# A change to a kernel

A Trainium2 kernel in raw Bass. Each change is traced through the code before it is run; then its result is given, and at the end why.

## The inputs

From the reference program:

~~~python
kernel_name = 'mk_xattn_ffn_d1_seqx_r8_8507f4'
~~~

The reference program's inputs, by name, type and shape:

~~~text
x: float32 [128, 64, 128]
ctx_1024: float32 [128, 64, 128]
L0_xattn_ig_kernel: float32 [384, 4]
L0_xattn_ig_bias: float32 [4]
L0_xattn_fg_kernel: float32 [384, 4]
L0_xattn_fg_bias: float32 [4]
L0_xattn_outnorm_weight: float32 [4, 32]
L0_ffn_ln_gamma: float32 [128]
L0_ffn_ln_beta: float32 [128]
L0_ffn_abel_w: float32 [128, 128]
L0_ffn_abel_b: float32 [128]
L0_ffn_moe_gate_w: float32 [128, 8]
L0_ffn_moe_gate_b: float32 [8]
L0_ffn_ew1: float32 [8, 128, 256]
L0_ffn_eb1: float32 [8, 256]
L0_ffn_ew2: float32 [8, 256, 128]
L0_ffn_eb2: float32 [8, 128]
L0_ffn_gens: float32 [3, 128, 128]
L0_ffn_gc_w: float32 [256, 1]
L0_ffn_gc_b: float32 [1]
~~~

## The kernel

This version passes the check below. Parts that the changes do not touch are left out, as marked.

~~~python
from contextlib import ExitStack
import concourse.bass as bass
from concourse import mybir
F32 = mybir.dt.float32
F32R = mybir.dt.float32r
BF16 = mybir.dt.bfloat16
ALU = mybir.AluOpType
ACT = mybir.ActivationFunctionType
AX_X = mybir.AxisListType.X
P = 128
S = 64
D = 128
NH = 4
DH = D // NH
SEQ = 8
C = 4
T = C * P
# ... lines 18 to 24 stand in the diff
EPS_HEAD = 1e-6
EPS_DEN = 1e-6
QK_SCALE = DH ** -0.5
NEG = -1e30
HALVINGS = 7
DEGREE = 8
NROT = 3
VECTOR_QUERY, VECTOR_ATTEND, VECTOR_NORM, VECTOR_ROUTE, VECTOR_MIX = 4, 5, 14, 14, 1
POOL_ATTEND, POOL_NORM, POOL_MIX = 1, 1, 1
POOL_EYES, POOL_XBD, POOL_STEPS = 3, 4, 16
JOBS, BIAS_JOB = 9, 5
def job_of(e):
    return e + (e > 4)
def job_bank(par, job):
    return 2 + (JOBS * par + job) % 2
class Links:
    def __init__(self, eng, sem, per_tile, tile):
        self.eng, self.sem, self.per_tile, self.base, self.n = eng, sem, per_tile, tile * per_tile, 0
# ... lines 43 to 48 left out
def after(eng, sem, value):
    if not isinstance(value, int) or value > 0:
        eng.wait_ge(sem, value)
def build(nc, x, ctx_in, ig_w, ig_b, fg_w, fg_b, onorm_w, ln_g, ln_b, abel_w, abel_b, mg_w, mg_b,
# ... lines 53 to 57 left out
    with ExitStack() as stack:
        def sb(name, shape, dt=F32):
            return stack.enter_context(nc.sbuf_tensor(name, shape, dt))
        def sem(name):
            return stack.enter_context(nc.semaphore(name))
        pa = stack.enter_context(nc.psum_tensor("pa", [P, 4, 512], F32))
        pb = stack.enter_context(nc.psum_tensor("pb", [P, 4, 512], F32))
# ... lines 65 to 76 left out
        w2r = sb("w2r", [P, E * HF, D])
# ... lines 78 to 80 left out
        b2t = sb("b2t", [P, C, E])
        b2m = sb("b2m", [32, C])
        b2b = sb("b2b", [32, C, D])
        b2p = sb("b2p", [96, C, D], F32R)
# ... lines 85 to 102 left out
        rot = sb("rot", [P, 2, D])
# ... lines 104 to 119 left out
        gt = sb("gt", [P, 2 * NH, C])
        gT = sb("gT", [32, P])
# ... lines 122 to 175 left out
        wr = sb("wr", [P, 2, C, E])
# ... lines 177 to 194 left out
        s_w1l = sem("s_w1l")
        s_w1 = sem("s_w1")
        s_w2 = sem("s_w2")
        s_gens = sem("s_gens")
        s_pool = sem("s_pool")
        s_setup_v = sem("s_setup_v")
        s_ready_v = sem("s_ready_v")
        s_gat_ps = sem("s_gat_ps")
        s_exp_ps = sem("s_exp_ps")
        s_exp_t = sem("s_exp_t")
        s_exp_u = sem("s_exp_u")
        s_rot_ps = sem("s_rot_ps")
        s_rot = sem("s_rot")
        s_w2_ps = sem("s_w2_ps")
        s_w2t = sem("s_w2t")
        s_w2r = sem("s_w2r")
# ... lines 211 to 216 stand in the diff
        s_v_attend = sem("s_v_attend")
        s_v_route = sem("s_v_route")
        s_v_norm = sem("s_v_norm")
        s_v_mix = sem("s_v_mix")
        s_g_attend = sem("s_g_attend")
        s_g_norm = sem("s_g_norm")
        s_g_mix = sem("s_g_mix")
        s_xvar = sem("s_xvar")
        s_xrstd = sem("s_xrstd")
        s_xq = sem("s_xq")
        s_xqT_ps = sem("s_xqT_ps")
        s_xqT = sem("s_xqT")
        s_cT_ps = sem("s_cT_ps")
        s_cT = sem("s_cT")
        s_xbd = sem("s_xbd")
        s_vbd = sem("s_vbd")
        s_g_ps = sem("s_g_ps")
        s_gt = sem("s_gt")
        s_gT_ps = sem("s_gT_ps")
        s_gT = sem("s_gT")
# ... lines 237 to 249 left out
        s_enm = sem("s_enm")
        s_hm = sem("s_hm")
# ... lines 252 to 291 left out
        def _(sp):
# ... lines 293 to 304 left out
            def gate_rows(u):
                sp.wait_ge(s_gT, u + 1)
                for j in range(2):
                    sp.dma_start(gr[:, j, :], gT[16 * j:16 * j + 16, :].rearrange("r (b t) -> r b t", b=2)
                                 ).then_inc(s_gr, 16)
            def decay_rows(u):
                sp.wait_ge(s_gs, u + 1)
                sp.dma_start(el[0:2 * NH].bitcast(F32), gs[:, :].bitcast(F32)).then_inc(s_erow, 16)
                for b in range(2):
                    sp.dma_start(er[2 * NH + b:EL_ROWS:2].bitcast(F32), ms[b::2, :].bitcast(F32)
                                 ).then_inc(s_erow, 16)
# ... lines 316 to 345 left out
            decay_rows(0)
            gate_rows(1)
            def body(t, par, stored=True):
                load(t + 2, par)
                decay_rows(t + 1)
# ... lines 351 to 358 left out
            decay_rows(TILES - 1)
# ... lines 360 to 364 left out
        def _(pool):
# ... lines 366 to 414 left out
            def values_split(u, par, link):
                pool.wait_ge(s_c[par], 32 * (u - par) + 64)
                after(pool, s_pv, u)
# ... lines 418 to 437 left out
            def base_sum(u, par):
                after(pool, s_db, u - 1)
# ... lines 440 to 446 left out
            def gate_abel(t, par):
                after(pool, s_zz, t)
# ... lines 449 to 458 left out
            def body(t, par, attend=True, norm=True, experts=True, mix=True):
                other = 1 - par
                link_a = Links(pool, s_g_attend, POOL_ATTEND, t + 2)
                link_n = Links(pool, s_g_norm, POOL_NORM, t + 1)
                link_m = Links(pool, s_g_mix, POOL_MIX, t - 1)
                if attend:
# ... lines 465 to 470 left out
                if attend:
                    values_split(t + 2, par, link_a)
# ... lines 473 to 478 left out
                if experts:
                    gate_abel(t, par)
                for stage, link in ((attend, link_a), (norm, link_n), (mix, link_m)):
# ... lines 482 to 501 left out
            body(TILES - 2, 0, attend=False)
            body(TILES - 1, 1, attend=False, norm=False)
# ... lines 504 to 507 left out
        def _(act):
            a = nc.scalar
            def gelu(t, e):
                for f in range(HF):
# ... lines 512 to 514 left out
                    else:
                        after(act, s_y_ps, JOBS * (t - 1) + job_of(e + 6) + 1)
                    a.activation(hT[:, e % 2, f, :], pb[:, f, :], ACT.Gelu, bias=b1[:, e, f:f + 1]).then_inc(s_h, 1)
            def gelu_abel(t, par):
                act.wait_ge(s_abp, t + 1)
                after(act, s_db, t - 1)
                a.activation(ab[:, par], abp[:, :, :], ACT.Gelu).then_inc(s_ab, 1)
            def query_t(u):
                act.wait_ge(s_xqT_ps, u + 1)
                after(act, s_g_ps, u)
                for q in range(2):
                    ins = a.activation(xqT[:, 256 * q:256 * q + 256].rearrange("d (g b s) -> d b g s", g=2, b=2),
                                       pa[:, 0, 256 * q:256 * q + 256].rearrange("d (b g s) -> d b g s", b=2, g=2),
                                       ACT.Copy)
                ins.then_inc(s_xqT, 1)
            def query_heads(u):
                act.wait_ge(s_xqT, u + 1)
                after(act, s_qk, 2 * u)
                for h in range(NH):
                    rows = slice(DH * h, DH * h + DH)
# ... lines 535 to 540 stand in the diff
            def log_sigmoid(u):
                act.wait_ge(s_gr, 32 * u + 32)
                a.activation(fabs[:, :], gr[:, 1, :], ACT.Abs).then_inc(s_fabs, 1)
                act.wait_ge(s_fabs, u + 1)
                a.activation(fexp[:, :], fabs[:, :], ACT.Exp, scale=-1.0).then_inc(s_fexp, 1)
                act.wait_ge(s_fexp, u + 1)
                a.activation(fln[:, :], fexp[:, :], ACT.Ln, bias=1.0).then_inc(s_fln, 1)
            def decay(u):
                act.wait_ge(s_enm_ps, u + 1)
                a.activation(enm[:, :, :].rearrange("p q n -> p (q n)"), pa[:, 2, 0:16], ACT.Exp,
                             scale=-1.0).then_inc(s_enm, 1)
                for n, q in enumerate((1, 0)):
                    act.wait_ge(s_e, 2 * u + n + 1)
                    a.activation(dm[:, 2 * q:2 * q + 2, :].rearrange("p k n -> p (k n)"), pa[:, 2 + q, :],
                                 ACT.Exp).then_inc(s_d, 1)
            def norm_t(u, par):
                act.wait_ge(s_yT_ps, u + 1)
                a.activation(xn[:, par, :], pa[:, 0, :], ACT.Identity, bias=lnb[:, 0:1],
                             scale=lng[:, 0:1]).then_inc(s_xn, 1)
            def route(u):
                act.wait_ge(s_dl, u + 1)
                a.activation(th[:, :], dl[:, :], ACT.Tanh, scale=0.5).then_inc(s_th, 1)
            def mix_gate(t):
                act.wait_ge(s_zs, t + 1)
                a.activation(zt[:, :], zs[:, :], ACT.Tanh, bias=hgcb[:, 0:1], scale=0.5).then_inc(s_zt, 1)
            def exp_square(n):
                act.wait_ge(s_exp_ps, n + 1)
                a.activation(um[:, (n + 1) % 2, :, :].rearrange("p r n -> p (r n)"), pb[:, 1, 0:NROT * P],
                             ACT.Copy).then_inc(s_exp_u, 1)
            def body(t, par, attend=True, norm=True, mix=True, routed=True):
                gelu(t, 0)
                if attend:
                    query_t(t + 2)
# ... lines 574 to 588 stand in the diff
                gelu_abel(t, par)
                gelu(t, 6)
                if attend:
                    decay(t + 2)
                gelu(t, 7)
                if norm:
                    norm_t(t + 1, 1 - par)
            def second_weights(bank, n, dest, done):
                act.wait_ge(s_w2_ps, n + 1)
                a.activation(dest[:, 4 * (n % 4):4 * (n % 4) + 4, :].rearrange("p r n -> p (r n)"), pb[:, bank, :],
                             ACT.Copy).then_inc(done, 1)
# ... lines 600 to 605 stand in the diff
            decay(0)
# ... lines 607 to 612 stand in the diff
            second_weights(2, 2, w2t, s_w2t)
            second_weights(3, 3, w2t, s_w2t)
            log_sigmoid(1)
            exp_square(8)
            exp_square(9)
            act.wait_ge(s_early, N_EARLY)
            norm_t(0, 0)
            exp_square(10)
            exp_square(11)
            decay(1)
            exp_square(12)
            route(0)
# ... lines 625 to 631 stand in the diff
                body(2 * i, 0)
                body(2 * i + 1, 1)
            body(TILES - 2, 0, attend=False)
            body(TILES - 1, 1, attend=False, norm=False)
            mix_gate(TILES - 1)
        @block.vector
        def _(dve):
            v = nc.vector
            g3 = "p r n -> p (r n)"
            steps = 0
            def step(ins):
                nonlocal steps
                steps += 1
                ins.then_inc(s_setup_v, 1)
                dve.wait_ge(s_setup_v, steps)
            def exp_start():
# ... lines 648 to 650 left out
                v.tensor_scalar(gat[:, :, :].rearrange(g3), pb[:, 0, 0:NROT * P], 2.0 ** -HALVINGS, None, ALU.mult)
# ... lines 652 to 656 left out
            def exp_step(n):
                dve.wait_ge(s_exp_ps, n + 1)
                tn = tm[:, (n + 1) % 2, :, :].rearrange(g3)
                un = um[:, (n + 1) % 2, :, :].rearrange(g3)
                k = DEGREE - 1 - n
                if k > 0:
                    v.scalar_tensor_tensor(out=tn, in0=pb[:, 0, 0:NROT * P], scalar=1.0 / k,
                                           in1=eye3[:, :, :].rearrange(g3), op0=ALU.mult,
                                           op1=ALU.add).then_inc(s_exp_t, 1)
                    v.scalar_tensor_tensor(out=un, in0=pb[:, 1, 0:NROT * P], scalar=1.0 / k,
                                           in1=eye3[:, :, :].rearrange(g3), op0=ALU.mult,
                                           op1=ALU.add).then_inc(s_exp_u, 1)
                else:
                    v.tensor_copy(tn, pb[:, 0, 0:NROT * P]).then_inc(s_exp_t, 1)
            def exp_end():
                for n in range(2):
                    dve.wait_ge(s_rot_ps, n + 1)
                    v.tensor_copy(rot[:, n, :], pb[:, 2 + n, 0:D]).then_inc(s_rot, 1)
            def biases_transposed():
                dve.wait_ge(s_b1_ps, 1)
                v.tensor_copy(b1[:, :, :].rearrange("p e f -> p (e f)"), pb[:, 2, 0:E * HF])
# ... lines 678 to 695 stand in the diff
                v.tensor_tensor(wgc[:, :].rearrange("d (j h) -> d j h", j=2), wgr[:, 1], wgr[:, 2],
                                ALU.add).then_inc(s_gates_v, 1)
            def fixed_rows():
                dve.wait_ge(s_pool, POOL_STEPS)
                v.tensor_copy(el[:, :, :, :], elc[:, :, :, :])
                v.tensor_copy(er[:, :, :, :], erc[:, :, :, :])
            def statistics(src, link):
                for c in range(C):
                    ins = v.bn_stats(st[:, c, :], src[:, c, :])
                link(ins)
                v.tensor_tensor(sdif[:, :], st[:, :, 1], st[:, :, 4], ALU.subtract)
                v.tensor_tensor(ssum[:, :], st[:, :, 1], st[:, :, 4], ALU.add)
                link(v.tensor_tensor(ssq[:, :], st[:, :, 2], st[:, :, 5], ALU.add))
                v.tensor_scalar(mean[:, :], ssum[:, :], 0.5, None, ALU.mult)
                link(v.scalar_tensor_tensor(out=sdif[:, :], in0=sdif[:, :], scalar=0.25, in1=sdif[:, :],
                                            op0=ALU.mult, op1=ALU.mult))
                link(v.scalar_tensor_tensor(out=vr[:, :], in0=ssq[:, :], scalar=1.0 / D, in1=sdif[:, :],
                                            op0=ALU.mult, op1=ALU.add))
            def query_stats(u, par, link):
                dve.wait_ge(s_x[par], 8 * (u - par) + 16)
                statistics(xs[:, par], link)
                v.tensor_scalar(var[:, :], vr[:, :], EPS_NORM, None, ALU.add).then_inc(s_xvar, 1)
            def query_norm(u, par):
                dve.wait_ge(s_xrstd, u + 1)
                after(dve, s_xqT_ps, u)
                for c in range(C):
                    ins = v.tensor_scalar(xq[:, c, :], xs[:, par, c, :], mean[:, c:c + 1], rstd[:, c:c + 1],
                                          ALU.subtract, ALU.mult)
                ins.then_inc(s_xq, 1)
            def context_t(u):
                dve.wait_ge(s_cT_ps, u + 1)
                after(dve, s_qk, 2 * u)
# ... lines 728 to 739 stand in the diff
                                            op0=ALU.min, op1=ALU.subtract))
                link(v.tensor_tensor_scan(cum[:, :], ones_row[:, :], lf[:, :], 0.0, ALU.mult, ALU.add))
                link(v.tensor_tensor(av[:, :], gr[:, 0, :], cum[:, :], ALU.subtract))
                link(v.tensor_tensor_scan(mx[:, :], av[:, :], av[:, :], -3.0e38, ALU.max, ALU.max))
                v.tensor_tensor(mld[:, :], cum[:, :], mx[:, :], ALU.add).then_inc(s_mld, 1)
                v.tensor_copy(gs[0:32, :], av[:, :])
                link(v.tensor_scalar(ms[0:32, :], mx[:, :], -1.0, None, ALU.mult))
                v.tensor_tensor(gs[32:64, :], av[:, :], gs[0:32, :].bitcast(F32), ALU.subtract)
                v.scalar_tensor_tensor(out=ms[32:64, :], in0=mx[:, :], scalar=-1.0, in1=ms[0:32, :].bitcast(F32),
                                       op0=ALU.mult, op1=ALU.subtract).then_inc(s_gs, 1)
            def decayed(u):
                after(dve, s_pv, u)
                for n, q in enumerate((1, 0)):
                    dve.wait_ge(s_qk, 2 * u + n + 1)
                    dve.wait_ge(s_d, 2 * u + n + 1)
                    v.scalar_tensor_tensor(out=ct[:, 2 * q:2 * q + 2, :].rearrange("p k n -> p (k n)"),
                                           in0=pa[:, q, :], scalar=QK_SCALE,
                                           in1=dm[:, 2 * q:2 * q + 2, :].rearrange("p k n -> p (k n)"),
                                           op0=ALU.mult, op1=ALU.mult).then_inc(s_ct, 1)
            def heads(u, link):
                dve.wait_ge(s_pv, u + 1)
                dve.wait_ge(s_enm, u + 1)
                hu = pa[:, 2:4, 0:2 * NH * V1].rearrange("p q (n d) -> p q n d", d=V1)
# ... lines 763 to 773 left out
                ins.then_inc(s_hm, 1)
                dve.wait_ge(s_hm, u + 1)
# ... lines 776 to 799 left out
            def norm_apply(u, link):
                dve.wait_ge(s_r2, u + 1)
                link(v.tensor_tensor(rr[:, :], r1[:, :], r2[:, :], ALU.mult))
                after(dve, s_yT_ps, u)
# ... lines 804 to 821 left out
            def first_expert(u, link):
                dve.wait_ge(s_lg_ps, u + 1)
                parts = [(slice(0, 3), pa[:, 1, 0:3 * (D + E)].rearrange("p (c n) -> p c n", c=3), 3),
                         (slice(3, 4), pa[:, 0, 0:D + E].unsqueeze(1), 1)]
# ... lines 826 to 829 left out
                after(dve, s_ab, u)
                for blocks, product, n in parts:
                    ins = v.tensor_tensor(abp[:, blocks, :], product[:, :, 0:D],
                                          bab[:, :].unsqueeze(1).broadcast_to([P, n, D]), ALU.add)
                ins.then_inc(s_abp, 1)
                dve.wait_ge(s_lg, u + 1)
                top_one(lg, k1, o1, m1, link)
            def second_expert(u, link):
                link(v.scalar_tensor_tensor(out=lg2[:, :, :], in0=o1[:, :, :], scalar=-3.0e38, in1=lg[:, :, :],
                                            op0=ALU.mult, op1=ALU.add))
                top_one(lg2, k2, o2, m2, link)
                v.tensor_tensor(dl[:, :], m1[:, :], m2[:, :], ALU.subtract).then_inc(s_dl, 1)
            def expert_weights(u, par, link):
                dve.wait_ge(s_th, u + 1)
                v.tensor_scalar(wa[:, :], th[:, :], 0.5, 0.5, ALU.mult, ALU.add)
                link(v.tensor_scalar(wb[:, :], th[:, :], -0.5, 0.5, ALU.mult, ALU.add))
                v.tensor_tensor(k1[:, :, :], o1[:, :, :], wa[:, :].unsqueeze(2).broadcast_to([P, C, E]), ALU.mult)
                link(v.tensor_tensor(k2[:, :, :], o2[:, :, :], wb[:, :].unsqueeze(2).broadcast_to([P, C, E]),
                                     ALU.mult))
# ... lines 849 to 855 stand in the diff
                v.tensor_tensor(wT[32:64, :], weights, wT[0:32, :].bitcast(F32), ALU.subtract).then_inc(s_wT, 1)
            def second_bias(t, par):
                dve.wait_ge(s_y, JOBS * t + BIAS_JOB)
                dve.wait_ge(s_y_ps, JOBS * t + BIAS_JOB + 1)
                v.tensor_tensor(acc[:, par], pb[:, job_bank(par, BIAS_JOB), :].rearrange("p (c d) -> p c d", c=C),
                                acc[:, par], ALU.add).then_inc(s_y, 1)
            def expert(t, par, e):
                job = job_of(e)
                if e == 0:
                    after(dve, s_db, t - 1)
                    dve.wait_ge(s_w, t + 1)
                else:
                    dve.wait_ge(s_y, JOBS * t + job)
                dve.wait_ge(s_y_ps, JOBS * t + job + 1)
                for c in range(C):
                    product, weight = pb[:, job_bank(par, job), D * c:D * c + D], wr[:, par, c, e:e + 1]
# ... lines 872 to 880 left out
            def mixed(t, par, link):
# ... lines 882 to 884 left out
                after(dve, s_out[par], 8 * (t - par))
# ... lines 886 to 889 left out
            def turn(t, par, attend=True, route=True, experts=True):
                link_q = Links(dve, s_v_query, VECTOR_QUERY, t + 2)
                link_r = Links(dve, s_v_route, VECTOR_ROUTE, t)
                if attend:
# ... lines 894 to 897 left out
                if attend:
                    query_norm(t + 2, par)
                if route:
                    first_expert(t, link_r)
                if experts:
                    expert(t - 1, 1 - par, 6)
                if attend:
                    context_t(t + 2)
                if route:
                    second_expert(t, link_r)
                if experts:
                    expert(t - 1, 1 - par, 7)
                if route:
                    expert_weights(t, par, link_r)
                    link_r.end()
            def main(t, par, attend=True, norm=True, mix=True):
                w, u, other = t + 2, t + 1, 1 - par
# ... lines 915 to 941 stand in the diff
                if norm:
                    norm_apply(u, link_n)
                second_bias(t, par)
                if attend:
                    decayed(w)
                expert(t, par, 5)
                if mix:
                    mixed(t - 1, other, link_m)
                for stage, link in ((attend, link_a), (norm, link_n), (mix, link_m)):
                    if stage:
                        link.end()
            link_a = Links(dve, s_v_attend, VECTOR_ATTEND, 0)
            query_stats(0, 0, Links(dve, s_v_query, VECTOR_QUERY, 0))
            query_norm(0, 0)
# ... lines 956 to 964 stand in the diff
            decay_rows(0, link_a)
            exp_step(3)
            query_stats(1, 1, Links(dve, s_v_query, VECTOR_QUERY, 1))
            query_norm(1, 1)
            decayed(0)
            exp_step(4)
            link_a.end()
            link_a = Links(dve, s_v_attend, VECTOR_ATTEND, 1)
# ... lines 973 to 982 stand in the diff
            norm_stats(0, link_n)
            exp_step(8)
            second_variance(0, link_n)
            decay_rows(1, link_a)
            norm_apply(0, link_n)
            exp_step(9)
            link_r = Links(dve, s_v_route, VECTOR_ROUTE, 0)
            norm_split(0, 0, link_r)
            dve.wait_ge(s_early, N_EARLY)
            v.tensor_scalar(hgcb[:, :], gcb[:, :], 0.5, None, ALU.mult)
            exp_step(10)
            first_expert(0, link_r)
            biases_transposed()
            exp_step(11)
            exp_step(12)
            decayed(1)
            second_expert(0, link_r)
            expert_weights(0, 0, link_r)
            exp_step(13)
# ... lines 1002 to 1006 left out
            link_a.end()
# ... lines 1008 to 1016 left out
            turn(TILES - 2, 0, attend=False)
            main(TILES - 2, 0, attend=False)
            turn(TILES - 1, 1, attend=False)
            main(TILES - 1, 1, attend=False, norm=False)
            turn(TILES, 0, attend=False, route=False)
# ... lines 1022 to 1024 left out
        def _(pe):
            m = nc.tensor
            def exp_start():
                pe.wait_ge(s_gens, 16)
                pe.wait_ge(s_pool, 2)
                for n in range(NROT):
                    ins = m.transpose(pb[:, 0, P * n:P * n + P], ga[:, n, :], ident[:, :])
                ins.then_inc(s_gat_ps, 1)
            def exp_step(n):
                pe.wait_ge(s_exp_t, n + 1)
                pe.wait_ge(s_exp_u, n + 1)
                for r in range(NROT):
                    t_, u_ = tm[:, n % 2, r, :], um[:, n % 2, r, :]
                    squaring = n >= DEGREE - 1
                    m.matmul(pb[:, 0, P * r:P * r + P], u_ if squaring else gat[:, r, :], t_, start=True, stop=True)
                    ins = m.matmul(pb[:, 1, P * r:P * r + P], t_ if squaring else ga[:, r, :], u_,
                                   start=True, stop=True)
                ins.then_inc(s_exp_ps, 1)
            def exp_end():
                fin = EXP_STEPS % 2
                pe.wait_ge(s_b1, 1)
                pe.wait_ge(s_exp_t, EXP_STEPS + 1)
                pe.wait_ge(s_exp_u, EXP_STEPS + 1)
                m.matmul(pb[:, 2, 0:D], um[:, fin, 1, :], tm[:, fin, 2, :], start=True, stop=True).then_inc(s_rot_ps, 1)
                pe.wait_ge(s_rot, 1)
                m.matmul(pb[:, 3, 0:D], um[:, fin, 0, :], rot[:, 0, :], start=True, stop=True).then_inc(s_rot_ps, 1)
            def second_weights_t(half):
                pe.wait_ge(s_w2, 16)
                if half == 1:
                    pe.wait_ge(s_w2t, 2)
                for n in range(E):
                    ins = m.transpose(pb[:, 2 + n // 4, P * (n % 4):P * (n % 4) + P], w2s[:, E * half + n, :],
                                      ident[:, :])
                    if n % 4 == 3:
                        ins.then_inc(s_w2_ps, 1)
            def biases_t():
                pe.wait_ge(s_early, N_EARLY)
                pe.wait_ge(s_w2t, 4)
                m.transpose(pb[:, 2, 0:E * HF], b1row[:, :], ident[0:E * HF, 0:E * HF])
# ... lines 1064 to 1076 stand in the diff
                after(pe, s_abp, u - 1)
                for c in range(C):
                    ins = m.transpose(pa[:, 0, P * c:P * c + P], xq[:, c, :], ident[:, :])
                ins.then_inc(s_xqT_ps, 1)
                pe.wait_ge(s_c[par], 32 * (u - par) + 64)
                for k in range(C):
                    ins = m.transpose(pa[:, 1, P * k:P * k + P], cs[:, par, k, :], ident[:, :])
                ins.then_inc(s_cT_ps, 1)
# ... lines 1085 to 1099 stand in the diff
                for q in (1, 0):
                    for g in range(2):
                        for b in range(2):
                            k = 2 * q + g
                            ins = m.matmul(pa[S * b:S * b + S, q, 256 * g:256 * g + 256],
                                           cT[:, P * k + S * b:P * k + S * b + S],
                                           xbd[:, 4 * q + 2 * b + g, :, :].rearrange("d h s -> d (h s)"),
                                           start=True, stop=True)
                    ins.then_inc(s_qk, 1)
# ... lines 1109 to 1114 stand in the diff
                            ins = m.matmul(pa[S * g:S * g + S, 2, 8 * n:8 * n + 8], mld[:, :], pick[:, n],
                                           start=True, stop=True)
                    ins.then_inc(s_enm_ps, 1)
                    pe.wait_ge(s_erow, 48 * u + 48)
                else:
                    pe.wait_ge(s_enm, u + 1)
                for g in range(2):
                    k = 2 * q + g
                    o = pa[:, 2 + q, 256 * g:256 * g + 256]
                    m.matmul(o, el[:, k].rearrange("r b t -> r (b t)"),
                             er[:, :, k, :], start=True, stop=False)
                    ins = m.matmul(o, ident_b[:, :], causal[:, :, :].rearrange("p h s -> p (h s)"),
                                   start=False, stop=True)
                ins.then_inc(s_e, 1)
            def values(u):
                pe.wait_ge(s_vbd, u + 1)
                for n, q in enumerate((1, 0)):
                    pe.wait_ge(s_ct, 2 * u + n + 1)
                    for g in range(2):
                        k = 2 * q + g
                        for h in range(NH):
                            ins = m.matmul(pa[S * g:S * g + S, 2 + q, 2 * V1 * h:2 * V1 * h + 2 * V1],
                                           ct[:, k, S * h:S * h + S],
                                           vbd[:, k, h].rearrange("p b d -> p (b d)"), start=True, stop=True)
                ins.then_inc(s_pv, 1)
            def norm_t(u):
                pe.wait_ge(s_yh, u + 1)
                for c in range(C):
                    ins = m.transpose(pa[:, 0, P * c:P * c + P], yh[:, c, :], ident[:, :])
                ins.then_inc(s_yT_ps, 1)
            def logits(u, par):
                pe.wait_ge(s_xn, u + 1)
                for c in range(C):
                    bank, col = (1, (D + E) * c) if c < 3 else (0, 0)
# ... lines 1149 to 1159 stand in the diff
                         start=True, stop=True).then_inc(s_y_ps, 1)
            def hidden(t, par, e):
                if e == 0:
                    pe.wait_ge(s_xns, t + 1)
                for f in range(HF):
                    after(pe, s_h, 16 * t + max(0, 2 * e + f - 1))
                    cols = slice(P * f, P * f + P)
                    m.matmul(pb[:, f, :], w1l[:, e, cols], xnh[:, par, :], start=True, stop=False)
                    m.matmul(pb[:, f, :], w1h[:, e, cols], xnl[:, par, :], start=False, stop=False)
                    m.matmul(pb[:, f, :], w1h[:, e, cols], xnh[:, par, :], start=False,
                             stop=True).then_inc(s_h_ps, 1)
            def output(t, par, e):
                job = job_of(e)
                after(pe, s_y, JOBS * t + job - 1)
                pe.wait_ge(s_h, 16 * t + 2 * e + 2)
                for c in range(C):
                    for f in range(HF):
                        ins = m.matmul(pb[:, job_bank(par, job), D * c:D * c + D], hT[:, e % 2, f, P * c:P * c + P],
                                       w2r[:, HF * e + f, :], start=(f == 0), stop=(f == HF - 1))
                ins.then_inc(s_y_ps, 1)
            def body(t, par, attend=True, norm=True, experts=True):
                w, u, other = t + 2, t + 1, 1 - par
                if experts:
                    hidden(t, par, 0)
                if attend:
                    transposes(w, par)
# ... lines 1186 to 1202 stand in the diff
                    scores(w)
                if experts:
                    hidden(t, par, 5)
                    output(t, par, 4)
                    hidden(t, par, 6)
                    second_bias(t, par)
                if attend:
                    exponents(w, 1)
                if experts:
                    output(t, par, 5)
                if attend:
                    exponents(w, 0)
                if experts:
                    hidden(t, par, 7)
                if attend:
                    values(w)
                if norm:
                    norm_t(u)
                if experts:
                    output(t, par, 6)
                if norm:
                    logits(u, other)
                if experts:
                    output(t, par, 7)
# ... lines 1227 to 1235 stand in the diff
            exp_step(2)
            second_weights_t(0)
            exp_step(3)
            pe.wait_ge(s_pool, POOL_STEPS)
            exponents(0, 1)
            exponents(0, 0)
# ... lines 1242 to 1249 stand in the diff
            exp_step(7)
            exp_step(8)
            exp_step(9)
            pe.wait_ge(s_xbd, 2)
            norm_t(0)
            exp_step(10)
            pe.wait_ge(s_early, N_EARLY)
            logits(0, 0)
            pe.wait_ge(s_abp, 1)
            scores(1)
            biases_t()
            exp_step(11)
            exponents(1, 1)
            exp_step(12)
            exponents(1, 0)
            exp_step(13)
# ... lines 1266 to 1272 stand in the diff
            body(1, 1)
            with pe.Fori(1, TILES // 2 - 1) as i:
                body(2 * i, 0)
                body(2 * i + 1, 1)
            body(TILES - 2, 0, attend=False)
            body(TILES - 1, 1, attend=False, norm=False)
_INS = ['x', 'ctx_1024', 'L0_xattn_ig_kernel', 'L0_xattn_ig_bias', 'L0_xattn_fg_kernel', 'L0_xattn_fg_bias',
        'L0_xattn_outnorm_weight', 'L0_ffn_ln_gamma', 'L0_ffn_ln_beta', 'L0_ffn_abel_w', 'L0_ffn_abel_b',
        'L0_ffn_moe_gate_w', 'L0_ffn_moe_gate_b', 'L0_ffn_ew1', 'L0_ffn_eb1', 'L0_ffn_ew2', 'L0_ffn_eb2',
        'L0_ffn_gens', 'L0_ffn_gc_w', 'L0_ffn_gc_b']
def kernel(**inputs):
    import numpy as _np
    import concourse.bacc as _bacc
    from concourse import mybir as _mybir
    from concourse.bass_utils import run_bass_kernel_spmd as _run
    nc = _bacc.Bacc("TRN2", target_bir_lowering=False, num_devices=1)
# ... lines 1289 to 1298 left out
~~~

## The check

Each version is built for the chip and then run in the instruction-level simulator with its race detector on. The run must end, and the outputs must be finite and agree with the reference within bounds. A version can fail by a data race, a semaphore race, a deadlock, NaN or inf, wrong values, a read of memory that it has not written, or a refusal by the build. The simulator fills memory that was never written with NaN and refuses most reads of bytes that still belong to an earlier tile.

## Change 1, to the kernel above

~~~diff
--- before.py
+++ after.py
@@ -18,7 +18,8 @@
 E = 8
 HID = 256
 HF = HID // P
-WT_COL = 512 - P
+G_COL = 272
+ROW_COL = 512 - P
 EL_ROWS = 2 * NH + 4
 V1 = DH + 1
 EPS_NORM = 1e-5
@@ -211,6 +212,8 @@
         s_b1_ps = sem("s_b1_ps")
         s_b1 = sem("s_b1")
         s_b2b = sem("s_b2b")
+        s_b2h = sem("s_b2h")
+        s_b2l = sem("s_b2l")
         s_x = [sem("s_x0"), sem("s_x1")]
         s_c = [sem("s_c0"), sem("s_c1")]
         s_v_query = sem("s_v_query")
@@ -535,6 +538,9 @@
                     ins = a.activation(xbd[rows, :, h, :], pa[rows, 0, :].rearrange("d (b s) -> d b s", b=SEQ),
                                        ACT.Copy)
                 ins.then_inc(s_xbd, 1)
+            def gates_out(u):
+                act.wait_ge(s_gT_ps, u + 1)
+                a.activation(gT[:, :], pa[0:32, 3, ROW_COL:ROW_COL + P], ACT.Copy).then_inc(s_gT, 1)
             def head_squares(u):
                 act.wait_ge(s_hc, u + 1)
                 a.activation(hsq[:, :, :], hc[:, :, :], ACT.Square).then_inc(s_hsq, 1)
@@ -574,15 +580,17 @@
                 if routed:
                     route(t)
                 gelu(t, 1)
+                if attend:
+                    gates_out(t + 2)
                 gelu(t, 2)
                 if norm:
                     head_squares(t + 1)
                 if attend:
                     query_heads(t + 2)
                 gelu(t, 3)
+                if attend:
+                    log_sigmoid(t + 2)
                 gelu(t, 4)
-                if attend:
-                    log_sigmoid(t + 2)
                 gelu(t, 5)
                 if mix:
                     mix_gate(t - 1)
@@ -600,6 +608,7 @@
             query_t(0)
             act.wait_ge(s_pool, POOL_XBD)
             query_heads(0)
+            gates_out(0)
             log_sigmoid(0)
             second_weights(2, 0, w2t, s_w2t)
             second_weights(3, 1, w2t, s_w2t)
@@ -607,6 +616,7 @@
             act.wait_ge(s_w1, 16)
             a.activation(w1h[:, :, :], w1f[:, :, :], ACT.Copy).then_inc(s_w1h, 1)
             query_t(1)
+            gates_out(1)
             head_squares(0)
             query_heads(1)
             exp_square(7)
@@ -625,7 +635,10 @@
             exp_square(13)
             second_weights(2, 6, w2r, s_w2r)
             second_weights(3, 7, w2r, s_w2r)
-            act.wait_ge(s_ready_v, 1)
+            act.wait_ge(s_b2b, 1)
+            a.activation(b2p[0:32, :, :], b2b[:, :, :], ACT.Copy).then_inc(s_b2h, 1)
+            a.activation(b2p[32:64, :, :], b2b[:, :, :], ACT.Copy).then_inc(s_b2h, 1)
+            act.wait_ge(s_b1, 1)
             body(0, 0, mix=False, routed=False)
             body(1, 1)
             with act.Fori(1, TILES // 2 - 1) as i:
@@ -678,18 +691,15 @@
                 v.tensor_copy(b2t[:, :, :], pb[:, 2, E * HF:E * HF + E].unsqueeze(1).broadcast_to([P, C, E])
                               ).then_inc(s_b1, 1)
             def expert_weights_turned():
-                for n in range(2):
-                    dve.wait_ge(s_w2_ps, 4 + n + 1)
-                    v.tensor_copy(w2r[:, 4 * n:4 * n + 4, :].rearrange(g3), pb[:, n, :])
                 dve.wait_ge(s_b1_ps, 2)
                 v.tensor_tensor(b2b[:, :, :], pa[0:32, 1, 0:D].unsqueeze(1).broadcast_to([32, C, D]),
                                 b2m[:, :].unsqueeze(2).broadcast_to([32, C, D]), ALU.mult).then_inc(s_b2b, 1)
-                dve.wait_ge(s_b2b, 1)
-                v.tensor_copy(b2p[0:32, :, :], b2b[:, :, :]).then_inc(s_b2b, 1)
-                v.tensor_copy(b2p[32:64, :, :], b2b[:, :, :])
-                dve.wait_ge(s_b2b, 2)
+                for n in range(2):
+                    dve.wait_ge(s_w2_ps, 4 + n + 1)
+                    v.tensor_copy(w2r[:, 4 * n:4 * n + 4, :].rearrange(g3), pb[:, n, :]).then_inc(s_ready_v, 1)
+                dve.wait_ge(s_b2h, 1)
                 v.tensor_tensor(b2p[64:96, :, :], b2b[:, :, :], b2p[0:32, :, :].bitcast(F32), ALU.subtract
-                                ).then_inc(s_ready_v, 1)
+                                ).then_inc(s_b2l, 1)
             def gate_weights():
                 dve.wait_ge(s_gate_w, 64)
                 v.tensor_copy(wgq[:, :].rearrange("d (j h) -> d j h", j=2), wgr[:, 0])
@@ -728,12 +738,9 @@
                 v.tensor_copy(cT[:, :], pa[:, 1, :]).then_inc(s_cT, 1)
             def gates_plus_bias(u):
                 dve.wait_ge(s_g_ps, u + 1)
-                v.tensor_tensor(gt[:, :, :], pa[:, 2, 0:32].rearrange("p (n k) -> p n k", k=C),
+                v.tensor_tensor(gt[:, :, :], pa[:, 3, G_COL:G_COL + 32].rearrange("p (n k) -> p n k", k=C),
                                 bg[:, :, :].rearrange("p j h -> p (j h)").unsqueeze(2).broadcast_to([P, 2 * NH, C]),
                                 ALU.add).then_inc(s_gt, 1)
-            def gates_out(u):
-                dve.wait_ge(s_gT_ps, u + 1)
-                v.tensor_copy(gT[:, :], pa[0:32, 2, P:2 * P]).then_inc(s_gT, 1)
             def decay_rows(u, link):
                 dve.wait_ge(s_fln, u + 1)
                 link(v.scalar_tensor_tensor(out=lf[:, :], in0=gr[:, 1, :], scalar=0.0, in1=fln[:, :],
@@ -849,7 +856,7 @@
                 v.tensor_tensor(wr[:, par], k1[:, :, :], k2[:, :, :], ALU.add).then_inc(s_w, 1)
             def weights_t(u):
                 dve.wait_ge(s_wT_ps, u + 1)
-                weights = pa[0:32, 3, WT_COL:WT_COL + P]
+                weights = pa[0:32, 3, ROW_COL:ROW_COL + P]
                 v.tensor_copy(wT[0:32, :], weights).then_inc(s_wTh, 1)
                 v.tensor_copy(wT[64:96, :], weights)
                 dve.wait_ge(s_wTh, u + 1)
@@ -915,27 +922,25 @@
                 link_a = Links(dve, s_v_attend, VECTOR_ATTEND, w)
                 link_n = Links(dve, s_v_norm, VECTOR_NORM, u)
                 link_m = Links(dve, s_v_mix, VECTOR_MIX, t - 1)
+                if attend:
+                    gates_plus_bias(w)
                 if norm:
                     heads(u, link_n)
                 expert(t, par, 0)
                 if norm:
                     head_variance(u, link_n)
-                if attend:
-                    gates_plus_bias(w)
                 expert(t, par, 1)
-                if attend:
-                    gates_out(w)
                 if norm:
                     head_scale(u)
                 expert(t, par, 2)
                 weights_t(t)
                 expert(t, par, 3)
+                if attend:
+                    decay_rows(w, link_a)
                 if norm:
                     norm_stats(u, link_n)
                 if mix:
                     mix_gate(t - 1)
-                if attend:
-                    decay_rows(w, link_a)
                 if norm:
                     second_variance(u, link_n)
                 expert(t, par, 4)
@@ -956,9 +961,8 @@
             exp_start()
             context_t(0)
             gate_weights()
+            gates_plus_bias(0)
             exp_step(0)
-            gates_plus_bias(0)
-            gates_out(0)
             exp_step(1)
             exp_step(2)
             fixed_rows()
@@ -973,10 +977,9 @@
             link_n = Links(dve, s_v_norm, VECTOR_NORM, 0)
             context_t(1)
             heads(0, link_n)
+            gates_plus_bias(1)
             exp_step(5)
             head_variance(0, link_n)
-            gates_plus_bias(1)
-            gates_out(1)
             exp_step(6)
             head_scale(0)
             exp_step(7)
@@ -1064,13 +1067,13 @@
                 m.transpose(pb[:, 2, E * HF:E * HF + E], b2s[:, :], ident[0:E, 0:E]).then_inc(s_b1_ps, 1)
             def expert_weights_turned():
                 pe.wait_ge(s_rot, 2)
+                m.matmul(pa[0:32, 1, 0:D], b2t[:, :, :].rearrange("p c e -> p (c e)"), rot[:, 1, :],
+                         start=True, stop=True).then_inc(s_b1_ps, 1)
                 for n in range(E * HF):
                     ins = m.matmul(pb[:, n // 4, P * (n % 4):P * (n % 4) + P], w2t[:, n, :], rot[:, 1, :],
                                    start=True, stop=True)
                     if n % 4 == 3:
                         ins.then_inc(s_w2_ps, 1)
-                m.matmul(pa[0:32, 1, 0:D], b2t[:, :, :].rearrange("p c e -> p (c e)"), rot[:, 1, :],
-                         start=True, stop=True).then_inc(s_b1_ps, 1)
             def transposes(u, par):
                 pe.wait_ge(s_xq, u + 1)
                 after(pe, s_ct, 2 * u)
@@ -1085,15 +1088,14 @@
             def gates(u):
                 pe.wait_ge(s_xqT, u + 1)
                 pe.wait_ge(s_cT, u + 1)
-                after(pe, s_hm, u)
                 for k in range(C):
-                    out_ = pa[:, 2, 0:32].rearrange("p (n k) -> p k n", k=C)[:, k]
+                    out_ = pa[:, 3, G_COL:G_COL + 32].rearrange("p (n k) -> p k n", k=C)[:, k]
                     m.matmul(out_, xqT[:, P * k:P * k + P], wgq[:, :], start=True, stop=False)
                     ins = m.matmul(out_, cT[:, P * k:P * k + P], wgc[:, :], start=False, stop=True)
                 ins.then_inc(s_g_ps, 1)
             def gates_t(u):
                 pe.wait_ge(s_gt, u + 1)
-                m.transpose(pa[0:32, 2, P:2 * P], gt[:, :, :].rearrange("p n k -> p (n k)"),
+                m.transpose(pa[0:32, 3, ROW_COL:ROW_COL + P], gt[:, :, :].rearrange("p n k -> p (n k)"),
                             ident[:, :]).then_inc(s_gT_ps, 1)
             def scores(u):
                 pe.wait_ge(s_xbd, u + 1)
@@ -1109,6 +1111,7 @@
             def exponents(u, q):
                 if q == 1:
                     pe.wait_ge(s_mld, u + 1)
+                    after(pe, s_hm, u)
                     for g in range(2):
                         pick = ident[0:32, 0:32].rearrange("r (h q g b) -> r g q h b", h=NH, q=2, g=2)[:, g]
                         for n in range(2):
@@ -1149,11 +1152,15 @@
                     ins = m.matmul(pa[:, bank, col:col + D + E], xn[:, par, P * c:P * c + P], wabg[:, :],
                                    start=True, stop=True)
                 ins.then_inc(s_lg_ps, 1)
-            def weights_t(t, par):
+            def weights_t(t, par, attend):
+                if attend:
+                    pe.wait_ge(s_gT, t + 3)
                 pe.wait_ge(s_w, t + 1)
-                m.transpose(pa[0:32, 3, WT_COL:WT_COL + P], wr[:, par].rearrange("p c e -> p (c e)"),
+                m.transpose(pa[0:32, 3, ROW_COL:ROW_COL + P], wr[:, par].rearrange("p c e -> p (c e)"),
                             ident[:, :]).then_inc(s_wT_ps, 1)
             def second_bias(t, par):
+                pe.wait_ge(s_b2h, 2)
+                pe.wait_ge(s_b2l, 1)
                 pe.wait_ge(s_wT, t + 1)
                 pe.wait_ge(s_y, JOBS * t + BIAS_JOB - 1)
                 m.matmul(pb[:, job_bank(par, BIAS_JOB), :], wT[:, :], b2p[:, :, :].rearrange("r c d -> r (c d)"),
@@ -1186,17 +1193,18 @@
                 if experts:
                     hidden(t, par, 1)
                     output(t, par, 0)
-                    hidden(t, par, 2)
                 if attend:
                     gates(w)
                 if experts:
+                    hidden(t, par, 2)
+                if attend:
+                    gates_t(w)
+                if experts:
                     output(t, par, 1)
-                if attend:
-                    gates_t(w)
                 if experts:
                     hidden(t, par, 3)
                     output(t, par, 2)
-                    weights_t(t, par)
+                    weights_t(t, par, attend)
                     hidden(t, par, 4)
                     output(t, par, 3)
                 if attend:
@@ -1227,9 +1235,9 @@
             pe.wait_ge(s_pool, 2)
             transposes(0, 0)
             exp_start()
-            exp_step(0)
             pe.wait_ge(s_gates_v, 1)
             gates(0)
+            exp_step(0)
             gates_t(0)
             exp_step(1)
             scores(0)
@@ -1242,8 +1250,8 @@
             exp_step(4)
             values(0)
             transposes(1, 1)
+            gates(1)
             exp_step(5)
-            gates(1)
             gates_t(1)
             exp_step(6)
             second_weights_t(1)
@@ -1266,7 +1274,8 @@
             values(1)
             exp_end()
             expert_weights_turned()
-            pe.wait_ge(s_ready_v, 1)
+            pe.wait_ge(s_b2b, 1)
+            pe.wait_ge(s_ready_v, 2)
             pe.wait_ge(s_w2r, 2)
             pe.wait_ge(s_w1l, 1)
             body(0, 0)
~~~

### Trace

1. Hunks in order.
- `WT_COL` becomes `ROW_COL` = 384; new `G_COL` = 272.
- New semaphores `s_b2h`, `s_b2l`.
- ACT gains `gates_out`: reads `pa[0:32, 3, 384:512]`, writes `gT`, increments `s_gT`.
- ACT `body`: `gates_out` after `gelu(t, 1)`; `log_sigmoid` before `gelu(t, 4)`.
- ACT prologue: `gates_out(0)`, `gates_out(1)`; two copies `b2b` to `b2p`; `s_ready_v` wait replaced by `s_b2b`, `s_b1`.
- DVE `expert_weights_turned`: `b2b` first, `w2r` copies increment `s_ready_v`, `b2p[64:96]` behind `s_b2h`.
- DVE `gates_plus_bias` reads bank 3, columns 272:304; DVE `gates_out` removed; `weights_t` renamed column.
- DVE `main` and prologue: `gates_plus_bias` and `decay_rows` earlier.
- PE: bias matmul first; `gates` and `gates_t` move to bank 3 of `pa`; `after(pe, s_hm, u)` moves from `gates` to `exponents(u, 1)`; `weights_t` waits `s_gT`; `second_bias` waits `s_b2h`, `s_b2l`; reordered body and prologue; final waits.

2. Layout of `pa` bank 3. `values` writes up to column 2·33·4 = 264, and `heads` reads `pa[:, 2:4, 0:264]`. Gates use 272:304 and the transposed rows 384:512, so these three are disjoint in bytes. `exponents(u, 1)` writes all 512 columns, read by ACT `decay`. The Trainium skill, "PSUM — Partial Sum Buffer", states that two different engines on one bank and quadrant collide even at disjoint columns, read against read included, so each pair is tested by bank.

3. Loop, `gates(w)` with w = t+2, against DVE `heads(t+1)`. PE writes bank 3 on all 128 partitions with `s_hm` no longer awaited. PE waits `s_cT >= w+1`, from `context_t(w)` in `turn(t)`, which follows `main(t-1)`, so `heads(t)` is behind. `main(t)` opens with `gates_plus_bias(w)`, waiting `s_g_ps >= w+1`, and only then runs `heads(t+1)`. For t = 0: `s_g_ps >= 3`, then `heads(1)`. The matmuls of `gates` are complete before that read begins.

4. Loop, `gates_t(w)` against `heads(t+1)`. PE waits only `pe.wait_ge(s_gt, u + 1)` and then transposes into `pa[0:32, 3, 384:512]`. `s_gt` is incremented by the `tensor_tensor` of `gates_plus_bias(w)`. The next DVE work is `heads(t+1)`, whose waits are `s_pv >= t+2` and `s_enm >= t+2`. Both were met in the previous PE and ACT bodies (`values(t+1)`, `decay(t+1)`). So one increment of `s_gt` releases the PE write to bank 3, quadrant 0, while the DVE reads of bank 3 on all partitions simply follow the same instruction in DVE's own order. Does any other line order them? Before `gates_t(w)` PE runs `hidden(t, par, 2)`, which waits `s_h` up to 16t+4, an ACT count. `gelu(t, 0)` and `gelu(t, 1)` wait on `s_h_ps` or `s_y_ps`, both PE counts, in the printed lines; lines 512 to 514 are left out. `output(t, par, 0)` waits `s_y >= 9t-1`, from the tile before. None of these lies after `heads(t+1)`. In the old code `after(pe, s_hm, u)` held `gates` and `gates_t` until `s_hm >= t+2`, the increment inside `heads(t+1)`. That wait now stands in `exponents(w, 1)`, far later. The write and the read are unordered in one bank and quadrant.

5. Loop, ACT `gates_out(w)` against `heads(t+1)`. ACT waits `s_gT_ps >= w+1` and reads bank 3, partitions 0:32. Nothing on that chain passes through `s_hm`, so an ACT read can overlap the DVE read. The old `gates_out` ran on DVE itself, behind `heads`. This is a second unordered pair in the same place.

6. Prologue, tile 1. DVE order is `context_t(1)`, `heads(0, link_n)`, `gates_plus_bias(1)`. PE order is `values(0)`, `transposes(1, 1)`, `gates(1)`. `gates(1)` waits `s_xqT >= 2` and `s_cT >= 2`. `s_cT` reaches 2 at the end of `context_t(1)`, and `heads(0)` follows at once with `s_pv >= 1` and `s_enm >= 1` already met. Eight matmuls into bank 3, columns 272:304, on 128 partitions, are thus released together with the DVE read of bank 3, columns 0:264. The removed `after(pe, s_hm, 1)` was the line that closed this. The bytes differ, the bank and quadrants are the same, and this is met before the pairs of steps 4 and 5. `gates_t(1)` is safe: `s_gt >= 2` comes from a DVE instruction after `heads(0)`, which ends its PSUM part with `dve.wait_ge(s_hm, u + 1)`.

7. Shared region 384:512. `weights_t(t)` on PE waits `s_gT >= t+3`, the ACT copy of tile t+2. `gates_t(w+1)` overwrites it after `second_bias(t)` waited `s_wT >= t+1`. For t = TILES-2 with no attend, the last `s_gT` count, TILES, was awaited at t = TILES-3. `exponents(w, 1)` follows `second_bias` and waits `s_mld >= w+1`, downstream of `gates_out(w)`, and `s_hm >= w`. PE `weights_t(t)` follows `output(t, par, 2)`, waiting `s_y >= 9t+1`, from `expert(t, 0)` after `heads`. These close.

8. `gT` rewrite. `gates_out(w)` overwrites what `gate_rows(w-1)` read by DMA. `log_sigmoid(w-1)` on ACT waited `s_gr >= 32w`, both DMAs complete, earlier in ACT order. Closed.

9. Deadlock test, t = 0. `gates_plus_bias(2)` needs PE `gates(2)`, behind `output(0, 0)`, which waits `s_h >= 2` and no positive `s_y`; `query_t(2)` follows `gelu(0, 0)`. `gates_out(2)` needs `gates_t(2)`, behind `hidden(0, 2)`: f = 0 waits `s_h >= 3`, f = 1 waits `s_h >= 4`, both from `gelu(0, 1)`, which precedes `gates_out`. `decay_rows(2)` on DVE needs `log_sigmoid(2)`, which needs SP `gate_rows(2)`; the SP body order is partly left out. `expert(0, 3)` before it needs `output(0, 3)`, behind `hidden(0, 4)`, waiting `s_h >= 8` from `gelu(0, 3)`, before `log_sigmoid`. No cycle shows.

10. Setup. The bias matmul into `pa[0:32, 1]` follows `values(1)`, which waited `s_ct >= 4`, so `decayed(1)` has left bank 1. `s_b1_ps` goes 1 then 2; `s_b2b` reaches 1; `s_b2h` 1 then 2, both from ACT, whose queue is strict FIFO; `s_ready_v` 2. PE waits `s_b2b >= 1` before `transposes(2)` rewrites bank 1, and `s_ready_v >= 2` before `hidden` rewrites `pb` banks 0 and 1. ACT reads `b1` after `s_b1 >= 1`, incremented by the DVE instruction after the `b1` copy. `second_bias` waits for all three parts of `b2p`. The ACT copies start at partitions 0 and 32 with 32 partitions; on an ACT write to float32r the Trainium skill does not say, which leaves a small chance of a build refusal.

11. Weighing. Counts balance, no cycle appears, and every byte-overlapping pair traced is ordered. Three pairs on `pa` bank 3 have no ordering line: `gates(1)` against `heads(0)`, met first, then `gates_t(t+2)` and `gates_out(t+2)` against `heads(t+1)` on every loop trip. Their columns are disjoint, so the failure depends on the check guarding by bank; a collision there is the forecast, with a pass as the second candidate.

Verdict before the run: it fails with a data race (chance of passing: 27 in 100).

### Result

The version failed with a data race.

~~~text
PsumBankConflict: PSUM bank conflict (core 0): PE WRITE(pa) and the earlier DVE READ(pa) both use PSUM bank 3, partitions 0-31, and nothing orders them: the earlier instruction is DVE instruction #63 and engine PE is only synchronized with DVE instructions through #62.
Prior Instruction I-1335 : DVE TensorScalarPtr wait:S[s_enm]>=1 out=[dt.float32@den_set:[[16, 128], [1, 16]]] in=[dt.float32@pa_set+1056:[[2048, 128], [512, 2], [33, 8]], -1, dt.float32@enm_set:[[16, 128], [1, 16]]] op0=AluOpType.mult reverse0=False op1=AluOpType.max reverse1=False apply_transpose=False is_tensor_scalar_addr=False is_scalar_tensor_tensor=True is_tensor_tensor_scan=False negate_second_output=False  update:S[s_v_norm]++1
Current Instruction I-2937 :  PE Matmult wait:S[s_cT]>=2 out=[dt.float32@pa_set+1808:[[2048, 128], [4, 8]]] in=[dt.float32@wgq_set:[[8, 128], [1, 8]], dt.float32@xqT_set:[[512, 128], [1, 128]]] start_tensor_calc=True stop_tensor_calc=False tile_size=(128, 128) tile_position=(0, 0) 
~~~

## Trying a fix

Step 6 found this pair: instruction I-2937 is the first matmul of `gates(1)`, released by `s_cT` at 2, and I-1335 is DVE #63 in `heads(0)`. Steps 4 and 5 found the same gap for `gates_t` and `gates_out`. `gates(1)` must precede `heads(0)`, and `gates_t` must await `s_hm`; restoring that wait in `gates` would deadlock `main`.

~~~diff
--- before.py
+++ after.py
@@ -977,6 +977,6 @@
             link_n = Links(dve, s_v_norm, VECTOR_NORM, 0)
             context_t(1)
+            gates_plus_bias(1)
             heads(0, link_n)
-            gates_plus_bias(1)
             exp_step(5)
             head_variance(0, link_n)
@@ -1096,4 +1096,5 @@
             def gates_t(u):
                 pe.wait_ge(s_gt, u + 1)
+                after(pe, s_hm, u)
                 m.transpose(pa[0:32, 3, ROW_COL:ROW_COL + P], gt[:, :, :].rearrange("p n k -> p (n k)"),
                             ident[:, :]).then_inc(s_gT_ps, 1)
~~~

`heads(0)` now starts after `s_g_ps` reaches 2, as `heads(t+1)` already does in `main`. `gates_t` waits for the last bank 3 read of `heads`, and `gates_out` inherits that through `s_gT_ps`. `gates(1)` needs nothing from `heads(0)`, and DVE reaches `heads` without `gates_t`, so no cycle shows. The remaining risk is a fault in left-out lines or in the moved setup that the first conflict hid; a pass is more likely. Chance of passing: 82 in 100.

The patched version passed the check.

The pass confirms that the two edits together cure the conflict; neither was tested alone, and the patched version was not run on a chip. The try says that `gates(1)` must precede `heads(0)`, which is too strong: by the printed lines, a wait for `s_hm` at 1 placed before the prologue's `gates(1)` alone, with the DVE order unchanged, would order that pair too (not run). Given up is any overlap of `gates_t` and `gates_out` with the part of `heads` up to its increment of `s_hm`, and `heads(0)` now waits for `gates(1)`. That `s_hm` follows the last bank 3 read of `heads` rests partly on left-out lines. The same wait in `exponents` is now redundant, because `gates_t(u)` precedes it on PE.

## Why change 1 failed

The rule is in the Trainium skill, "PSUM — Partial Sum Buffer": two engines on one bank and quadrant collide even at disjoint columns. Before the change, `after(pe, s_hm, u)` in `gates` held PE back until `heads` had raised `s_hm`. On a chip, an overlap in time raises `PSUM_COLLISION` and can give the reader wrong data (not run).

The trace in hindsight. The forecast was right. Step 6 decided it, ranking `gates(1)` against `heads(0)` first.

The results settle two doubts: the check guards by bank, as step 11 required, and the build accepts the ACT copies into `b2p` questioned in step 10. The failing run stopped before the pairs of steps 4 and 5, so no run showed them as conflicts; the patched version orders both through `s_hm`. It also needs that wait for `gates_t(1)`, which step 6 called safe: with `gates_plus_bias(1)` moved ahead of `heads(0)`, `s_gt` alone no longer places it after the read.

Five steps rested on left-out lines: step 3 on the DVE loop that calls `turn` and `main`, step 4 on the `gelu` waits, step 6 on where `heads` ends its PSUM reads (for `gates_t(1)`), step 7 on the `s_y` increment in `expert`, and step 9 on the SP order.

To carry over. When a matmul output moves into free columns of a PSUM bank, or a wait moves away from it, list every other engine's access to that bank and quadrant, in the prologue as well as the loop, and find the semaphore that orders each pair; disjoint columns do not separate them.
